# A change to a kernel

A Trainium2 kernel in raw Bass. Each change is traced through the code before it is run; then its result is given, and at the end why.

## The inputs

From the reference program:

~~~python
kernel_name = 'mk_adaln_d1_jaxref_r4_19ba95'
~~~

The reference program's inputs, by name, type and shape:

~~~text
L0_attn_u: float32 [2, 2048, 512]
L0_attn_W_in: float32 [2320, 512]
L0_attn_W_conv: float32 [1280, 1, 4]
L0_attn_b_conv: float32 [1280]
L0_attn_dt_bias: float32 [16]
L0_attn_A_log: float32 [16]
L0_attn_Dp: float32 [16]
L0_attn_norm_w: float32 [1024]
L0_attn_W_out: float32 [512, 1024]
L0_ffn_wq_gate: int32 [1408, 512]
L0_ffn_s_gate: float32 [1408]
L0_ffn_wq_up: int32 [1408, 512]
L0_ffn_s_up: float32 [1408]
L0_ffn_wq_down: int32 [512, 1408]
L0_ffn_s_down: float32 [512]
L0_c: float32 [2, 512]
L0_wmod: float32 [512, 3072]
~~~

## The kernel

This version passes the check below. Parts that the changes do not touch are left out, as marked.

~~~python
from contextlib import ExitStack
import concourse.bass as bass
from concourse import mybir
F32 = mybir.dt.float32
FR = mybir.dt.float32r
I32 = mybir.dt.int32
ALU = mybir.AluOpType
ACT = mybir.ActivationFunctionType
AX_X = mybir.AxisListType.X
P = 128
EPS = 1e-5
FLOOR = 0.25
# ... lines 13 to 16 left out
def before(n):
    return n - 1
def after(n):
    return n + 1
def wait(eng, sem, n, per, c):
    v = count(n, per, c)
    if v > 0:
        eng.wait_ge(sem, v)
# ... lines 25 to 30 left out
class Setup:
    ROWS = 3
    def __init__(self, nc, T, A, sem):
        self.nc, self.T, self.A = nc, T, A
        KD = T.D // P
# ... lines 36 to 38 left out
        self.mod_in = [[sem(f"mod_in{s}_{half}") for half in range(2)] for s in range(6)]
        self.silu_c_done, self.mod_done, self.mod_read, self.cols_done, self.cols_read = (
            sem(s) for s in ("silu_c_done", "mod_done", "mod_read", "cols_done", "cols_read"))
# ... lines 42 to 44 left out
        self.win_high, self.win_low, self.const_step = sem("win_high"), sem("win_low"), sem("const_step")
        self.a_done, self.a_ready, self.wout_scaled = sem("a_done"), sem("a_ready"), sem("wout_scaled")
        self.wout_high, self.wout_low = sem("wout_high"), sem("wout_low")
        flat = lambda t: t[:, :, :].rearrange("p a b -> p (a b)")
        block = lambda t, k, n: t[:, 0:k * n].rearrange("p (k n) -> p k n", n=n)
        self.stage = [(block(flat(A.siluz), KD, T.ZQ + T.H), 0, KD, Z, X0),
                      (block(flat(A.raw), KD, 5 * P), 0, KD, X0, X0 + 5 * P),
                      (block(flat(A.xc[1]), KD, 5 * P), 0, KD, X0 + 5 * P, X0 + 10 * P),
                      (block(A.S[0], 2, 4 * P), 0, 2, 0, 4 * P),
# ... lines 54 to 65 stand in the diff
        T, A = self.T, self.A
# ... lines 67 to 73 left out
        for row, src in ((A.dtb, T.dtb), (A.negA, T.alog), (A.Drow, T.Dp)):
            act.dma_start(row[:], src.rearrange("(a h) -> a h", a=1).broadcast_to([P, src.shape[0]])) \
# ... lines 76 to 88 stand in the diff
        with nc.allow_non_contiguous_dma(reason="columns of the condition"):
# ... lines 90 to 93 left out
        for i in range(len(self.stage)):
# ... lines 95 to 109 stand in the diff
        step = self.const_step
# ... lines 111 to 120 left out
            nc.gpsimd.memset(A.tail[b][:], 0.0).then_inc(step, 1)
# ... lines 122 to 129 stand in the diff
        buf, k0, k1, n0, n1 = self.stage[i]
        act.wait_ge(self.win_in[i], 16)
        self.nc.scalar.activation(self.A.Whi[:, k0:k1, n0:n1], buf, ACT.Copy).then_inc(self.win_high, 1)
    def low(self, dve, i):
        A = self.A
        buf, k0, k1, n0, n1 = self.stage[i]
# ... lines 136 to 144 left out
        nc, A = self.nc, self.A
# ... lines 146 to 156 left out
        self.nc.scalar.activation(self.A.negA[:], self.A.negA[:], ACT.Exp).then_inc(self.a_done, 1)
# ... lines 158 to 167 stand in the diff
        A, KH = self.A, len(self.wo_stage)
        for k in range(self.T.DI // P - KH):
# ... lines 170 to 178 stand in the diff
                .then_inc(self.wout_low, 1)
    def read_params(self, dve):
        nc, T, A = self.nc, self.T, self.A
# ... lines 182 to 197 left out
        nc, A = self.nc, self.A
# ... lines 199 to 222 left out
        T, A = self.T, self.A
        self.nc.vector.tensor_tensor(T.gate2c[:], T.gate2c[:], A.sdown.unsqueeze(2).broadcast_to([P, T.D // P, 2]),
                                     ALU.mult).then_inc(self.gate_step, 1)
    def tensor(self, pe, transpose_ln):
# ... lines 227 to 233 left out
        pe.wait_ge(self.win_low, 1)
    def section(self, pe, s):
        KD = self.T.D // P
        if s >= 2:
            pe.wait_ge(self.mod_read, s - 1)
# ... lines 239 to 245 stand in the diff
        A = self.A
# ... lines 247 to 251 left out
        for k in range(self.T.D // P):
            mm = self.nc.tensor.transpose(self.cols[s][:, k, :], self.mod_rows[s % 2][:, k * P:(k + 1) * P],
                                          A.ident[0:2, 0:2])
        mm.then_inc(self.cols_done, 1)
    def turn_params(self, pe):
        T, A = self.T, self.A
# ... lines 258 to 261 left out
        for k in range(4):
            mm = self.nc.tensor.transpose(self.turned[:, r + k * m:r + (k + 1) * m], w[:, k, :], A.ident[0:m, 0:m])
        mm.then_inc(self.param_turned, 1)
    def gate_rows(self, pe):
        A = self.A
        for b in range(2):
            pe.wait_ge(self.spread_done, b + 1)
            pe.wait_ge(self.mod_read, 5 + b)
            for k in range(self.T.D // P):
                mm = self.nc.tensor.matmul(A.psum[5 + b][:, k * P:(k + 1) * P], A.gsp[b][:, k, :], A.ident[:],
                                           start=True, stop=True)
            mm.then_inc(self.rows_done, 1)
# ... lines 274 to 280 stand in the diff
    HH = H // 2
    W = HH * HD
# ... lines 283 to 285 left out
    ZQ = T.ZQ
    Z = DI - ZQ
    sem = lambda name: ctx.enter_context(nc.semaphore(name))
    setup = Setup(nc, T, A, sem)
# ... lines 290 to 296 stand in the diff
    t_filled, t_emptied = sem("t_filled"), sem("t_emptied")
    yoff_done, ydiag_done, state_done = sem("yoff_done"), sem("ydiag_done"), sem("state_done")
    silu_done, siluq_done, e3_done, edt_done, decay_done, sq_done = (
        sem(s) for s in ("silu_done", "siluq_done", "e3_done", "edt_done", "decay_done", "sq_done"))
    stats_step, normed, split, softplus_step, sums_step = (
        sem(s) for s in ("stats_step", "normed", "split", "softplus_step", "sums_step"))
    conv_even, conv_odd = sem("conv_even"), sem("conv_odd")
    tail_step, diff_done, G_masked, M_done, Xdec_done = (
        sem(s) for s in ("tail_step", "diff_done", "G_masked", "M_done", "Xdec_done"))
    yoff_read, ydiag_read, S_step = sem("yoff_read"), sem("ydiag_read"), sem("S_step")
    rstd_step, XD_done, y_summed, gate_z, gated, rs_step, out_step = (
        sem(s) for s in ("rstd_step", "XD_done", "y_summed", "gate_z", "gated", "rs_step", "out_step"))
    accs, tps = A.psum[0:2], A.psum[2:4]
    small, yoff, ydiag, state = A.psum[4:8]
# ... lines 311 to 314 left out
    gT, Wo = (A.gThi, A.gTlo), (A.Wohi, A.Wolo)
# ... lines 316 to 336 left out
    def t_wait(eng, sem_, n, key, back):
        r, off, m = t_slot(n, key)
        wait(eng, sem_, m, T_USES, off + r + back)
        return tps[(r + off) % 2 if n != N else 0]
    block = ctx.enter_context(nc.Block())
    def turns(prologue, first, turn):
        prologue()
        first()
# ... lines 345 to 355 left out
    def has_before(n):
        return n != 0
# ... lines 358 to 360 left out
    def _(sp):
# ... lines 362 to 383 left out
        def load_resid(u, b, c):
# ... lines 385 to 387 left out
                wait(sp, x1_out[NC - 1], u, 16, 0)
# ... lines 389 to 394 stand in the diff
                load_wq(n, -1)
            if has_next(n):
# ... lines 397 to 419 stand in the diff
                        load_wq(n, 1)
# ... lines 421 to 427 stand in the diff
                    wait(sp, out_step, u, 2 * NC, 2 * (c + 1))
                    sp.dma_start(rows(x1_d, 1 - b, u, c), A.xr[:]).then_inc(x1_out[c], 16)
                    if c == 0:
                        load_resid(u, b, 1)
            if n == N - 1:
                t_wait(sp, t_filled, n, ("ln", 1), 1)
# ... lines 434 to 494 left out
    def _(act):
# ... lines 496 to 553 left out
        def evac_x(n, u, c):
            for f in range(2):
                ps = t_wait(act, t_filled, n, ("x", c, f), 1)
                if f == 0:
                    wait(act, ydiag_done, u, 2 * NC, 2 * c)
# ... lines 559 to 561 left out
                nc.scalar.activation(A.X[:, f * W:(f + 1) * W], ps[:, 0:W], ACT.Copy).then_inc(t_emptied, 1)
        def evac_B(n, u, c):
# ... lines 564 to 581 stand in the diff
            wait(act, Xdec_done, u, NC, 0)
            wait(act, yoff_read, u, 2 * NC, 0)
# ... lines 584 to 590 stand in the diff
            nc.scalar.activation(A.sp[1][:], A.sp[1][:], ACT.Exp).then_inc(edt_done, 1)
        def square(u, c):
            wait(act, gated, u, NC, c + 1)
            wait(act, rs_step, u, 2 * NC, 2 * c + 2 - 2 * NC)
            nc.scalar.activation(A.XD[:], A.yt[:], ACT.Square, accum_out=A.ssq[:, c:c + 1]).then_inc(sq_done, 1)
# ... lines 596 to 600 left out
        def first():
# ... lines 602 to 632 left out
# ... lines 633 to 639 stand in the diff
# ... lines 640 to 646 left out
            exp_decay(n, 0, 0)
            widen_second(n)
# ... lines 649 to 656 stand in the diff
            own, bef, nxt = has_own(n), has_before(n), has_next(n)
# ... lines 658 to 669 left out
            if own:
                silu_q(n, b)
                evac_tile(n, b, 3)
# ... lines 673 to 678 stand in the diff
            if bef:
                evac_B(n, u, 1)
            if own:
                evac_tile(n, b, 5)
                silu_tile(n, b, 1)
# ... lines 684 to 690 stand in the diff
# ... lines 691 to 695 left out
            if own:
# ... lines 697 to 700 left out
# ... lines 701 to 707 stand in the diff
# ... lines 708 to 714 left out
            if own:
# ... lines 716 to 720 left out
                exp_decay(n, 0, 0)
# ... lines 722 to 724 left out
# ... lines 725 to 732 stand in the diff
            evac_x(n, u, 0)
            ff.silu_gate(act, 0, 1)
# ... lines 735 to 750 stand in the diff
# ... lines 751 to 755 left out
    def _(dve):
# ... lines 757 to 831 left out
        def sums(n):
            wait(dve, cs_done, n, 1, 1)
            wait(dve, e3_done, n, 1, 0)
            wait(dve, cs_out, n, 16, 0)
            wait(dve, diff_done, n, 2 * NC, 0)
            nc.vector.tensor_copy(A.s3[:, 0:2 * NC * H], small[:, 0:2 * NC * H]).then_inc(sums_step, 1)
            wait(dve, sums_step, n, 3, 1)
            nc.vector.tensor_tensor(A.s3[:, 2 * NC * H:3 * NC * H], A.s3[:, NC * H:2 * NC * H],
# ... lines 840 to 850 stand in the diff
            wait(dve, G_done, u, 1, 1)
            wait(dve, M_done, u, 2 * NC, 0)
            nc.vector.tensor_tensor(A.Gm[:], small[:, 0:NC * P].rearrange("p (c l) -> p c l", c=NC),
                                    A.triu[:].unsqueeze(1).broadcast_to([P, NC, P]), ALU.mult).then_inc(G_masked, 1)
        def scores(u, c, f):
# ... lines 856 to 862 stand in the diff
            o = kind * NC * H + c * H + f * HH
            return A.e3[:, o:o + HH].unsqueeze(2).broadcast_to([P, HH, HD])
        def heads(x, f):
            return x[:, f * W:(f + 1) * W].rearrange("p (h d) -> p h d", h=HH)
        def decay_X(n, u, c):
            t_wait(dve, t_emptied, n, ("x", c, 1), 1)
# ... lines 869 to 876 left out
        def read_yoff(n, u, b, c, f):
            wait(dve, yoff_done, u, 2 * NC, 2 * c + f + 1)
            if f == 0:
# ... lines 880 to 884 left out
                wait(dve, e3_done, u, 1, 1)
                if u == 0 and c == 0:
                    dve.wait_ge(setup.const_step, 11)
            nc.vector.tensor_tensor(heads(A.yt, f), yoff[:, 0:W].rearrange("p (h d) -> p h d", h=HH), e3(0, c, f),
                                    ALU.mult).then_inc(yoff_read, 1)
        def decay_S(u, b, c, f):
            if u != N - 1 or c == 0:
                wait(dve, yoff_done, u, 2 * NC, 2 * c + f + 1)
                nc.vector.tensor_tensor(heads(A.S[1 - b], f), heads(A.S[1 - b], f), e3(1, c, f),
                                        ALU.mult).then_inc(S_step, 1)
        def read_ydiag(u, c, f):
            wait(dve, ydiag_done, u, 2 * NC, 2 * c + f + 1)
            wait(dve, XD_done, u, NC, c + 1)
            nc.vector.tensor_tensor(A.XD[:, f * W:(f + 1) * W], ydiag[:, 0:W], A.XD[:, f * W:(f + 1) * W],
                                    ALU.add).then_inc(ydiag_read, 1)
        def gate(n, u, b, c):
            wait(dve, yoff_read, u, 2 * NC, 2 * c + 2)
            wait(dve, ydiag_read, u, 2 * NC, 2 * c + 2)
            nc.vector.tensor_tensor(A.yt[:], A.yt[:], A.XD[:], ALU.add).then_inc(y_summed, 1)
            wait(dve, y_summed, u, NC, c + 1)
            a_wait(dve, a_emptied, u, ("z", 2 * c + 1), 1)
            nc.vector.tensor_tensor(A.yt[:, 0:Z], A.yt[:, 0:Z], A.siluz[:, c, :], ALU.mult).then_inc(gate_z, 1)
            wait(dve, siluq_done, u, 1, 1)
            nc.vector.tensor_tensor(A.yt[:, Z:], A.yt[:, Z:], A.zdt[1 - b][:, c, 0:ZQ], ALU.mult).then_inc(gated, 1)
            wait(dve, gate_z, u, NC, c + 1)
        def read_state(u, b, c, f):
            wait(dve, state_done, u, 2 * NC, 2 * c + f + 1)
# ... lines 912 to 922 stand in the diff
# ... lines 923 to 931 left out
        def first():
# ... lines 933 to 995 left out
# ... lines 996 to 1007 stand in the diff
            own, bef, nxt = has_own(n), has_before(n), has_next(n)
            if bef:
                mask_G(u)
                scores(u, 0, 0)
                read_yoff(n, u, b, 0, 0)
                scores(u, 0, 1)
                read_yoff(n, u, b, 0, 1)
                decay_S(u, b, 0, 0)
                decay_S(u, b, 0, 1)
# ... lines 1017 to 1024 stand in the diff
                conv(n, b, 0, 2)
                conv(n, b, 1, 0)
            if bef:
                decay_X(n, u, 0)
                read_ydiag(u, 0, 1)
            if own:
                softplus(n, 0)
# ... lines 1032 to 1037 stand in the diff
                conv(n, b, 2, 1)
# ... lines 1039 to 1056 left out
            if own:
                softplus(n, 9)
# ... lines 1059 to 1068 stand in the diff
                softplus(n, 14)
# ... lines 1070 to 1076 left out
            if own:
# ... lines 1078 to 1081 left out
                conv(n, b, 5, 2)
                conv(n, b, 6, 1)
                conv(n, b, 7, 0)
            if bef:
                read_ydiag(u, 1, 0)
            conv(n, b, 7, 1)
            if own:
                conv(n, b, 6, 2)
                sums(n)
                conv(n, b, 7, 2)
            if bef:
                read_yoff(n, u, b, 1, 1)
                decay_S(u, b, 1, 1)
                read_ydiag(u, 1, 1)
                decay_X(n, u, 1)
                gate(n, u, b, 1)
            if nxt:
# ... lines 1099 to 1104 left out
# ... lines 1105 to 1111 stand in the diff
            if bef:
                read_state(u, b, 1, 0)
            if own:
                conv(n, b, 9, 1)
# ... lines 1116 to 1122 stand in the diff
                split_h(after(n), n, 0)
                split_h(after(n), n, 1)
# ... lines 1125 to 1131 stand in the diff
            scores(u, 0, 0)
            ff.read_rows(dve)
            ff.hidden(dve, 0, 0)
            scores(u, 0, 1)
            read_yoff(n, u, b, 0, 0)
            decay_S(u, b, 0, 0)
            read_yoff(n, u, b, 0, 1)
            decay_S(u, b, 0, 1)
            read_ydiag(u, 0, 0)
            ff.hidden(dve, 0, 1)
            decay_X(n, u, 0)
            read_ydiag(u, 0, 1)
# ... lines 1144 to 1156 stand in the diff
            read_yoff(n, u, b, 1, 1)
            decay_S(u, b, 1, 1)
            read_ydiag(u, 1, 1)
            gate(n, u, b, 1)
# ... lines 1161 to 1167 stand in the diff
            ff.norm(dve, 1, 0)
# ... lines 1169 to 1174 left out
    @block.tensor
    def _(pe):
# ... lines 1177 to 1182 stand in the diff
                    for q in range(2):
                        k = 2 * j + q
                        mm = nc.tensor.transpose(ps[:, q * SC + c * P:q * SC + (c + 1) * P],
                                                 A.xl[c][:, k * P:(k + 1) * P], A.ident[:])
                mm.then_inc(t_filled, 1)
        def product(out, pairs, parts):
            last = len(pairs) * len(parts) - 1
            i = 0
            for wp, ap in parts:
                for lhs, rhs in pairs:
                    mm = nc.tensor.matmul(out, lhs(wp, ap), rhs(wp, ap), start=(i == 0), stop=(i == last))
# ... lines 1194 to 1253 left out
        def y_off(u, b, c, f):
# ... lines 1255 to 1261 left out
            if c:
                wait(pe, S_step, u, 4 * NC, 4 * c)
            else:
                wait(pe, S_step, before(u), 4 * NC, 0)
            nc.tensor.matmul(yoff[:, 0:W], A.xc[1 - b][:, MX - 1, s], A.S[1 - b][:, f * W:(f + 1) * W],
                             start=True, stop=True).then_inc(yoff_done, 1)
        def y_diag(n, u, c, f):
            wait(pe, M_done, u, 2 * NC, 2 * c + f + 1)
            t_wait(pe, t_emptied, n, ("x", c, f), 1)
            wait(pe, ydiag_read, u, 2 * NC, 2 * c + f)
            for h in range(HH):
# ... lines 1273 to 1279 stand in the diff
        def states(n, u, c, f):
            wait(pe, Xdec_done, u, NC, c + 1)
            t_wait(pe, t_emptied, n, ("x", c, 2), 1)
            if f:
                wait(pe, S_step, u, 4 * NC, 4 * c + 3)
            else:
                wait(pe, S_step, u, 4 * NC, 4 * c)
            nc.tensor.matmul(state[:, 0:W], A.Btok[:], A.X[:, f * W:(f + 1) * W],
                             start=True, stop=True).then_inc(state_done, 1)
        def transpose_g(n, u, c):
            wait(pe, gated, u, NC, c + 1)
# ... lines 1291 to 1307 stand in the diff
            if n != N:
                ps = a_wait(pe, a_emptied, n, ("out", c), -1)
            elif c == 0:
                wait(pe, S_step, u, 4 * NC, 4)
# ... lines 1312 to 1317 left out
            for k in range(KI - KH):
                mm = nc.tensor.matmul(ps[:], A.gT[:, k, :], A.Wo[:, k, :], start=False, stop=(k == KI - KH - 1))
# ... lines 1320 to 1353 left out
        def turn(n, b):
# ... lines 1355 to 1364 left out
                project_zdt(n, 1)
            if bef:
                y_off(u, b, 0, 1)
                y_diag(n, u, 0, 0)
            if own:
                project_tile(n, 0)
                project_tile(n, 1)
            if bef:
                y_diag(n, u, 0, 1)
            if own:
                project_tile(n, 2)
            if bef:
                transpose_B(n, u, b, 0)
# ... lines 1378 to 1395 left out
                project_tile(n, 7)
            if bef:
                y_off(u, b, 1, 0)
                y_diag(n, u, 1, 0)
            if own:
                cumulate(n)
                project_tile(n, 8)
            if bef:
                project_out(n, u, 0)
            if own:
                project_tile(n, 9)
            if bef:
                y_off(u, b, 1, 1)
                y_diag(n, u, 1, 1)
            if own:
                project_z(n, 0)
                project_z(n, 1)
# ... lines 1413 to 1463 left out
class FeedForward:
    TURNS = [(0, 0, 256), (0, 256, 256)] + \
# ... lines 1466 to 1469 left out
        self.nc, self.T, self.B = nc, T, B
        self.KD, self.KH = T.D // P, T.HID // P
        self.N = len(self.TURNS)
        self.NC = [size // P for _, _, size in self.TURNS]
# ... lines 1474 to 1477 left out
        self.t_filled, self.t_emptied = sem("ff_t_filled"), sem("ff_t_emptied")
# ... lines 1479 to 1493 left out
    def hidden_tile(self, t, part, m):
        B, KH = self.B, self.KH
        if t == 0:
            return B.hidhi[:, :, :].rearrange("p m s -> p (m s)")[:, (part * KH + m) * 256:(part * KH + m + 1) * 256]
        return (B.hidhi, B.hidlo)[part][:, m, 0:self.TURNS[t][2]]
# ... lines 1499 to 1505 stand in the diff
        wg_d, wu_d = (w.rearrange("(k p n) -> p k n", p=P, n=T.HID) for w in w_flat[0:2])
        wd_d = w_flat[2].rearrange("(k p n) -> p k n", p=P, n=T.D)
        for g, (m0, m1) in enumerate(self.HID_GROUPS):
# ... lines 1509 to 1514 stand in the diff
        for c in range(self.NC[t]):
            wait(sp, self.t_filled, t - 2, self.KD, self.KD)
            sp.dma_start(self.B.xl[c][:], self.rows_of(self.T.x1, t, c)).then_inc(self.x_in[c], 16)
    def sync(self, sp):
        B, T = self.B, self.T
# ... lines 1520 to 1559 left out
    def evac_ln(self, act, t, tiles):
        T, B, KD = self.T, self.B, self.KD
# ... lines 1562 to 1569 left out
    def scalar(self, act):
        KD = self.KD
# ... lines 1572 to 1596 left out
        nc, B, KD, size = self.nc, self.B, self.KD, self.TURNS[t][2]
# ... lines 1598 to 1687 left out
        nc, B, KD, KH = self.nc, self.B, self.KD, self.KH
# ... lines 1689 to 1734 left out
def adaln_block(nc, T):
    T.D, T.DI, T.CD, T.H, T.HD, T.S, T.HID = 512, 1024, 1280, 16, 64, 2048, 1408
    T.NIN = T.DI + T.CD + T.H
    T.SC, T.SC2 = 256, 512
    T.ZQ = 256
    KD, KI, MX, KH = T.D // P, T.DI // P, T.CD // P, T.HID // P
    NC = T.SC // P
    T.x1 = nc.dram_tensor("x1_scratch", [2, T.S, T.D], F32, kind="Internal").ap()
    T.wf = nc.dram_tensor("widened_scratch", list(T.wq.shape), F32, kind="Internal").ap()
    T.cs_d = nc.dram_tensor("sums_scratch", [NC, T.H, P], F32, kind="Internal").ap()
    with ExitStack() as outer:
        def sb(ctx, name, shape, dt=F32):
            return ctx.enter_context(nc.sbuf_tensor(name, shape, dt))
        psum = [outer.enter_context(nc.psum_tensor(f"bank{i}", [P, 512], F32)) for i in range(8)]
        T.modc = sb(outer, "modc", [P, 4, KD, 2])
        T.neg_half = sb(outer, "neg_half", [P, 1])
        T.gate2c, T.wtop = sb(outer, "gate2_cols", [P, KD, 2]), sb(outer, "wtop", [P, 1])
        T.params = sb(outer, "params", [P, MX + KI + 2 * KH + KD])
        T.sgate, T.sup = T.params[:, MX + KI:MX + KI + KH], T.params[:, MX + KI + KH:MX + KI + 2 * KH]
# ... lines 1754 to 1757 left out
        T.gate_row = [sb(outer, f"gate_row{b}", [P, T.D]) for b in range(2)]
        with ExitStack() as ctx:
# ... lines 1760 to 1763 left out
            xc0, S0 = sb(ctx, "xBC0", [P, MX, T.SC]), sb(ctx, "state0", [P, T.DI])
            zdt0 = sb(ctx, "z_dt0", [P, NC, T.ZQ + T.H])
# ... lines 1766 to 1773 stand in the diff
# ... lines 1774 to 1784 left out
            A.siluz = sb(ctx, "silu_z", [P, NC, T.DI - T.ZQ])
            A.zdt = [zdt0, sb(ctx, "z_dt1", [P, NC, T.ZQ + T.H])]
            A.sp = [sb(ctx, f"softplus{j}", [P, NC, T.H]) for j in range(6)]
# ... lines 1788 to 1800 stand in the diff
# ... lines 1801 to 1824 left out
def kernel(**inputs):
# ... lines 1826 to 1830 left out
    def put(name, a):
        a = np.ascontiguousarray(a)
        arrays[name] = a
        return nc.dram_tensor(name, a.shape, mybir.dt.from_np(a.dtype), kind="ExternalInput").ap()
    T = Tensors()
    T.x = put("x", inputs["L0_attn_u"])
# ... lines 1837 to 1839 left out
    T.winT = put("W_inT", np.concatenate([w_in[:, :di], w_in[:, -h:], w_in[:, di:-h]], axis=1))
    T.woutT = put("W_outT", np.asarray(inputs["L0_attn_W_out"]).T)
    T.wconv = put("W_conv", inputs["L0_attn_W_conv"])
    T.bconv = put("b_conv", inputs["L0_attn_b_conv"])
    T.dtb = put("dt_bias_in", inputs["L0_attn_dt_bias"])
    T.alog = put("A_log", inputs["L0_attn_A_log"])
    T.Dp = put("Dp", inputs["L0_attn_Dp"])
    T.normw = put("norm_w", inputs["L0_attn_norm_w"])
    wq = [np.ascontiguousarray(np.asarray(inputs[f"L0_ffn_wq_{w}"]).T).reshape(-1, 512) for w in ("gate", "up", "down")]
    T.wq = put("wqT", np.concatenate(wq, axis=0))
    T.sgate_in = put("s_gate", inputs["L0_ffn_s_gate"])
    T.sup_in = put("s_up", inputs["L0_ffn_s_up"])
    T.sdown = put("s_down", inputs["L0_ffn_s_down"])
    T.cT = put("cT_in", np.asarray(inputs["L0_c"]).T)
    T.wmod = put("w_mod", inputs["L0_wmod"])
    T.out = nc.dram_tensor("out", inputs["L0_attn_u"].shape, F32, kind="ExternalOutput").ap()
# ... lines 1856 to 1858 left out
~~~

## The check

Each version is built for the chip and then run in the instruction-level simulator with its race detector on. The run must end, and the outputs must be finite and agree with the reference within bounds. A version can fail by a data race, a semaphore race, a deadlock, NaN or inf, wrong values, a read of memory that it has not written, or a refusal by the build. The simulator fills memory that was never written with NaN and refuses most reads of bytes that still belong to an earlier tile.

## Change 1, to the kernel above

~~~diff
--- before.py
+++ after.py
@@ -54,12 +54,16 @@
                       (block(A.S[1], 2, 4 * P), 2, 4, 0, 4 * P),
                       (block(A.yt, KD, Z - 4 * P), 0, KD, 4 * P, Z)]
         self.win_in = [sem(f"win_in{i}") for i in range(len(self.stage))]
-        self.wm = [block(flat(t), KD, T.D) for t in (A.L[0], A.L[1], A.L[0], A.L[1], A.Wo, A.xc[1])]
+        L, xc, half = [flat(t) for t in A.L], [flat(t) for t in A.xc], 2 * T.D
+        pair = lambda a, b: (block(a, 2, T.D), block(b, 2, T.D))
+        self.wm = [pair(*L), pair(xc[0], xc[0][:, half:2 * half]), pair(*L), pair(*L),
+                   pair(xc[1], xc[1][:, half:2 * half]), pair(*A.S)]
         self.mod_bank = [A.psum[5 + s % 2][0:2, :] for s in range(6)]
-        self.mod_rows = [flat(A.gT)[0:2, :], A.XD[0:2, 0:T.D]]
+        self.mod_rows = [flat(A.zdt[1])[0:2, 0:T.D], A.XD[0:2, 0:T.D]]
         self.cols = [A.psum[7][:, 2 * KD * s:2 * KD * (s + 1)].rearrange("p (k b) -> p k b", b=2) for s in range(6)]
         self.gates = {2: A.gate1c, 5: T.gate2c}
-        self.wo_stage = [A.ob[:], A.xr[:], A.yt[:, 0:T.D], A.yt[:, T.D:2 * T.D]]
+        self.wo_stage = [A.ob[:], A.xr[:], A.yt[:, 0:T.D], A.yt[:, T.D:2 * T.D],
+                         L[0][:, 0:T.D], L[0][:, T.D:2 * T.D], L[1][:, 0:T.D]]
         self.prow, self.wrow = flat(A.Gm)[:, 0:P], A.X[:, 0:4 * P]
         self.turned = A.psum[4]
     def load_params(self, act):
@@ -76,13 +80,13 @@
                 .then_inc(self.row_in, 16)
     def sync(self, sp, load_x):
         nc, T, A = self.nc, self.T, self.A
-        KH = T.DI // P // 2
+        KH = len(self.wo_stage)
         w_mod = T.wmod.rearrange("(k p) (s n) -> s p k n", p=P, s=6)
         w_in = T.winT.rearrange("(k p) n -> p k n", p=P)
         def section(s):
             for half in range(2):
                 k = slice(2 * half, 2 * half + 2)
-                sp.dma_start(self.wm[s][:, k, :], w_mod[s][:, k, :]).then_inc(self.mod_in[s][half], 16)
+                sp.dma_start(self.wm[s][half], w_mod[s][:, k, :]).then_inc(self.mod_in[s][half], 16)
         def win(i):
             buf, k0, k1, n0, n1 = self.stage[i]
             sp.dma_start(buf, w_in[:, k0:k1, n0:n1]).then_inc(self.win_in[i], 16)
@@ -95,15 +99,16 @@
             win(i)
         for s in range(2, 6):
             if s < 4:
-                sp.wait_ge(self.mod_done, s - 1)
-            elif s == 5:
-                sp.wait_ge(self.win_low, 3)
+                sp.wait_ge(self.mod_done, 2 * s - 3)
+            else:
+                sp.wait_ge(self.win_low, 2 * s - 5)
             section(s)
         for k in range(KH):
             if k == 2:
                 sp.wait_ge(self.win_low, len(self.stage))
+            elif k == 4:
+                sp.wait_ge(self.mod_done, 4)
             sp.dma_start(self.wo_stage[k], T.woutT[k * P:(k + 1) * P, :]).then_inc(self.wout_in, 16)
-        sp.wait_ge(self.mod_done, 5)
         sp.dma_start(A.Wo[:], T.woutT[KH * P:, :].rearrange("(k p) n -> p k n", p=P)).then_inc(self.wout_in, 16)
     def gpsimd(self, pool, rstd):
         nc, T, A = self.nc, self.T, self.A
@@ -122,8 +127,8 @@
         rstd()
         pool.wait_ge(self.win_low, 2)
         nc.gpsimd.memset(A.raw[:, :, 0:3], 0.0).then_inc(step, 1)
+        pool.wait_ge(self.mod_done, 6)
         for b in range(2):
-            pool.wait_ge(self.win_low, 4 + b)
             nc.gpsimd.memset(A.S[b][:], 0.0).then_inc(step, 1)
         pool.wait_ge(self.row_in, 16 * self.ROWS)
     def high(self, act, i):
@@ -158,10 +163,11 @@
     def read_gate_row(self, act, b):
         act.wait_ge(self.rows_done, b + 1)
         self.nc.scalar.activation(self.T.gate_row[b][:], self.A.psum[5 + b][:], ACT.Copy).then_inc(self.rows_read, 1)
-    def wout_hi(self, act):
+    def wout_hi(self, act, k0, k1):
         A = self.A
         act.wait_ge(self.wout_in, 16 * (len(self.wo_stage) + 1))
-        for k, w in enumerate(self.wo_stage):
+        for k in range(k0, k1):
+            w = self.wo_stage[k]
             self.nc.scalar.activation(A.Wohi[:, k, :], w, ACT.Identity, scale=A.normw[:, k:k + 1]) \
                 .then_inc(self.wout_high, 1)
     def wout_scale(self, act):
@@ -170,9 +176,10 @@
             w = A.Wo[:, k, :]
             self.nc.scalar.activation(w, w, ACT.Identity, scale=A.normw[:, KH + k:KH + k + 1]) \
                 .then_inc(self.wout_scaled, 1)
-    def wout_lo(self, dve):
+    def wout_lo(self, dve, k0, k1):
         A = self.A
-        for k, w in enumerate(self.wo_stage):
+        for k in range(k0, k1):
+            w = self.wo_stage[k]
             dve.wait_ge(self.wout_high, k + 1)
             self.nc.vector.scalar_tensor_tensor(A.Wolo[:, k, :], w, A.normw[:, k:k + 1],
                                                 A.Wohi[:, k, :].bitcast(F32), ALU.mult, ALU.subtract) \
@@ -239,7 +246,7 @@
         for k in range(KD):
             if k % 2 == 0:
                 pe.wait_ge(self.mod_in[s][k // 2], 16)
-            mm = self.nc.tensor.matmul(self.mod_bank[s], self.A.sc[:, k, :], self.wm[s][:, k, :],
+            mm = self.nc.tensor.matmul(self.mod_bank[s], self.A.sc[:, k, :], self.wm[s][k // 2][:, k % 2, :],
                                        start=(k == 0), stop=(k == KD - 1))
         mm.then_inc(self.mod_done, 1)
     def turn_cols(self, pe, s):
@@ -274,7 +281,7 @@
 def mixer_stage(nc, T, A, ff, ctx):
     D, DI, H, HD = T.D, T.DI, T.H, T.HD
     KD, KI = D // P, DI // P
-    KH = KI // 2
+    KH = KI - 1
     MX = T.CD // P
     SC, NC = T.SC, T.SC // P
     N = 2 * T.S // SC
@@ -290,7 +297,7 @@
     resid_in, cs_out = sem("resid_in"), sem("cs_out")
     wq_in, wq_out, widened, measured, top_step = (
         sem(s) for s in ("wq_in", "wq_out", "widened", "measured", "top_step"))
-    ghi_done, glo_done = sem("ghi_done"), sem("glo_done")
+    glo_done = sem("glo_done")
     x_in, cs_in, x1_out = ([sem(f"{s}{c}") for c in range(NC)] for s in ("x_in", "cs_in", "x1_out"))
     cs_done, G_done = sem("cs_done"), sem("G_done")
     a_filled, a_emptied = sem("a_filled"), sem("a_emptied")
@@ -389,6 +396,16 @@
             if u == 0 and c == 0:
                 sp.wait_ge(setup.wout_low, KI // 2)
             sp.dma_start(A.xr[:], rows(x_d, 1 - b, u, c)).then_inc(resid_in, 16)
+        def load_sums(u, c, f):
+            if c:
+                wait(sp, ydiag_done, u, 2 * NC, f + 1)
+            elif u:
+                wait(sp, ydiag_done, before(u), 2 * NC, 2 + f + 1)
+            else:
+                sp.wait_ge(setup.wout_low, KH)
+            sp.dma_start(A.L[f][:].rearrange("p h l -> p (h l)"),
+                         T.cs_d[c, f * HH:(f + 1) * HH].rearrange("h l -> (h l)").rearrange("(a x) -> a x", a=1)
+                         .broadcast_to([P, HH * P])).then_inc(cs_in[f], 16)
         def turn(n, b):
             u = before(n)
             if n in EXTRA:
@@ -397,23 +414,21 @@
                 load_x(after(n), 1 - b)
             if has_before(n):
                 load_resid(u, b, 0)
+            if has_before(n) and n != N:
+                for f in range(2):
+                    load_sums(u, 1, f)
             if n in EXTRA:
                 store_wq(n, -1)
             if has_own(n):
                 load_wq(n, 0)
                 wait(sp, sums_step, n, 3, 3)
-                for c in range(NC):
-                    wait(sp, cs_in[c], u, 16, 16)
+                for f in range(2):
+                    wait(sp, cs_in[f], u, 16 * NC, 16 * NC)
                 sp.dma_start(T.cs_d.rearrange("c h l -> (c h) l"), A.csT[:]).then_inc(cs_out, 16)
                 wait(sp, cs_out, n, 16, 16)
             for c in range(NC):
-                if n == 0:
-                    sp.wait_ge(setup.mod_done, 3 + c)
                 if has_own(n):
-                    wait(sp, ydiag_done, u, 2 * NC, 2 * (c + 1))
-                    sp.dma_start(A.L[c][:].rearrange("p h l -> p (h l)"),
-                                 T.cs_d[c].rearrange("h l -> (h l)").rearrange("(a x) -> a x", a=1)
-                                 .broadcast_to([P, H * P])).then_inc(cs_in[c], 16)
+                    load_sums(n, 0, c)
                     if c == 0:
                         store_wq(n, 0)
                     elif n != N - 1:
@@ -421,7 +436,7 @@
                     else:
                         a_wait(sp, a_filled, n, ("z", 3), 1)
                         sp.wait_ge(wq_out, NWQ * 16)
-                        ff.load_weights(sp)
+                        ff.load_weights(sp, lambda f: load_sums(n, 1, f))
                 if c == 1 and has_own(n) and n != N - 1:
                     store_wq(n, 1)
                 if has_before(n):
@@ -564,18 +579,18 @@
             ps = t_wait(act, t_filled, n, ("x", c, 2), 1)
             wait(act, state_done, u, 2 * NC, 2 * c)
             nc.scalar.activation(A.Btok[:], ps[:, 0:P], ACT.Copy).then_inc(t_emptied, 1)
-        def evac_g(n, u, c):
-            ps = t_wait(act, t_filled, n, ("g", c, 0), 1)
+        def evac_g(n, u, c, f):
+            ps = t_wait(act, t_filled, n, ("g", c, f), 1)
             if c:
                 a_wait(act, a_filled, n, ("out", 0), 1)
             elif u != 0:
                 a_wait(act, a_filled, u, ("out", 1), 1)
-            nc.scalar.activation(A.gThi[:, :, :].rearrange("p k t -> p (k t)"), ps[:, 0:W], ACT.Copy) \
-                .then_inc(ghi_done, 1)
-            ps = t_wait(act, t_filled, n, ("g", c, 1), 1)
-            wait(act, glo_done, u, NC, c + 1)
-            nc.scalar.activation(A.gT[:, :, :].rearrange("p k t -> p (k t)"), ps[:, 0:W], ACT.Copy) \
-                .then_inc(t_emptied, 2)
+            k0, k1 = 4 * f, min(4 * f + 4, KH)
+            last = nc.scalar.activation(A.gThi[:, k0:k1, :].rearrange("p k t -> p (k t)"),
+                                        ps[:, 0:(k1 - k0) * P], ACT.Copy)
+            if f:
+                last = nc.scalar.activation(A.gT[:, 0, :], ps[:, (k1 - k0) * P:W], ACT.Copy)
+            last.then_inc(t_emptied, 1)
         def exp_sums(u):
             wait(act, sums_step, u, 3, 3)
             wait(act, S_step, u, 4 * NC, 0)
@@ -584,7 +599,7 @@
             nc.scalar.activation(A.e3[:], A.s3[:], ACT.Exp).then_inc(e3_done, 1)
         def exp_decay(u, c, f):
             wait(act, diff_done, u, 2 * NC, 2 * c + f + 1)
-            x = A.L[c][:, f * HH:(f + 1) * HH, :]
+            x = A.L[f][:]
             nc.scalar.activation(x, x, ACT.Exp).then_inc(decay_done, 1)
         def exp_dt(n):
             wait(act, softplus_step, n, SP_STEPS, 2)
@@ -633,7 +648,8 @@
             silu_tile(n, b, 5)
             setup.wout_scale(act)
             silu_z(n, 0)
-            setup.wout_hi(act)
+            setup.wout_hi(act, 0, 4)
+            setup.wout_hi(act, 4, KH)
             setup.read_gate_row(act, 0)
             silu_tile(n, b, 6)
             silu_z(n, 1)
@@ -649,8 +665,6 @@
             exp_decay(n, 0, 1)
             setup.read_gate_row(act, 1)
             exp_sums(n)
-            exp_decay(n, 1, 0)
-            exp_decay(n, 1, 1)
             measure_second(n)
         def turn(n, b):
             u = before(n)
@@ -673,6 +687,8 @@
                 evac_tile(n, b, 4)
                 silu_tile(n, b, 0)
             if bef:
+                exp_decay(u, 1, 0)
+                exp_decay(u, 1, 1)
                 evac_x(n, u, 1)
             if own:
                 measure_extra(n)
@@ -684,7 +700,8 @@
                 silu_tile(n, b, 2)
                 evac_tile(n, b, 6)
             if bef:
-                evac_g(n, u, 0)
+                evac_g(n, u, 0, 0)
+                evac_g(n, u, 0, 1)
             if own:
                 evac_tile(n, b, 7)
             if bef:
@@ -701,7 +718,8 @@
                 silu_tile(n, b, 3)
                 silu_z(n, 1)
             if bef:
-                evac_g(n, u, 1)
+                evac_g(n, u, 1, 0)
+                evac_g(n, u, 1, 1)
             if own:
                 silu_tile(n, b, 4)
                 silu_z(n, 2)
@@ -725,8 +743,6 @@
             if own:
                 exp_decay(n, 0, 1)
                 measure_second(n)
-                exp_decay(n, 1, 0)
-                exp_decay(n, 1, 1)
         def drain():
             n, u = N, N - 1
             ff.silu_gate(act, 0, 0)
@@ -735,16 +751,20 @@
             ff.silu_gate(act, 0, 2)
             evac_B(n, u, 0)
             ff.silu_gate(act, 0, 3)
+            exp_decay(u, 1, 0)
             evac_x(n, u, 1)
-            evac_g(n, u, 0)
+            evac_g(n, u, 0, 0)
+            evac_g(n, u, 0, 1)
             square(u, 0)
+            exp_decay(u, 1, 1)
             ff.silu_gate(act, 0, 4)
             ff.silu_gate(act, 0, 5)
             ff.silu_gate(act, 0, 6)
             scale_out(n, u, 0)
             ff.silu_gate(act, 0, 7)
             ff.silu_gate(act, 0, 8)
-            evac_g(n, u, 1)
+            evac_g(n, u, 1, 0)
+            evac_g(n, u, 1, 1)
             square(u, 1)
             ff.silu_gate(act, 0, 9)
             ff.silu_gate(act, 0, 10)
@@ -840,11 +860,11 @@
                                     A.s3[:, 0:NC * H], ALU.subtract).then_inc(sums_step, 1)
             nc.vector.tensor_copy(A.csT[:], small[0:NC * H, 2 * P:3 * P]).then_inc(sums_step, 1)
         def diff(u, c, f):
-            if f == 0:
-                wait(dve, cs_in[c], u, 16, 16)
-                wait(dve, sums_step, u, 3, 3)
-            for h in range(f * HH, (f + 1) * HH):
-                last = nc.vector.tensor_scalar(A.L[c][:, h, :], A.L[c][:, h, :], A.s3[:, c * H + h:c * H + h + 1],
+            wait(dve, cs_in[f], u, 16 * NC, 16 * (c + 1))
+            wait(dve, sums_step, u, 3, 3)
+            for h in range(HH):
+                g = c * H + f * HH + h
+                last = nc.vector.tensor_scalar(A.L[f][:, h, :], A.L[f][:, h, :], A.s3[:, g:g + 1],
                                                0.0, ALU.subtract, ALU.min)
             last.then_inc(diff_done, 1)
         def mask_G(u):
@@ -856,7 +876,7 @@
             if c == 0 and f == 0:
                 wait(dve, G_masked, u, 1, 1)
             wait(dve, decay_done, u, 2 * NC, 2 * c + f + 1)
-            x = A.L[c][:, f * HH:(f + 1) * HH, :]
+            x = A.L[f][:]
             nc.vector.tensor_tensor(x, x, A.Gm[:, c, :].unsqueeze(1).broadcast_to([P, HH, P]), ALU.mult) \
                 .then_inc(M_done, 1)
         def e3(kind, c, f):
@@ -912,11 +932,11 @@
             wait(dve, S_step, u, 4 * NC, 4 * c + 2)
             s = A.S[1 - b][:, f * W:(f + 1) * W]
             nc.vector.tensor_tensor(s, state[:, 0:W], s, ALU.add).then_inc(S_step, 1)
-        def low_g(n, u, c):
-            wait(dve, ghi_done, u, NC, c + 1)
-            ps = t_wait(dve, t_filled, n, ("g", c, 0), 1)
-            nc.vector.tensor_tensor(A.gTlo[:, :, :].rearrange("p k t -> p (k t)"), ps[:, 0:W],
-                                    A.gThi[:, :, :].rearrange("p k t -> p (k t)").bitcast(F32),
+        def low_g(n, u, c, f):
+            ps = t_wait(dve, t_emptied, n, ("g", c, f), 1)
+            k0, k1 = 4 * f, min(4 * f + 4, KH)
+            nc.vector.tensor_tensor(A.gTlo[:, k0:k1, :].rearrange("p k t -> p (k t)"), ps[:, 0:(k1 - k0) * P],
+                                    A.gThi[:, k0:k1, :].rearrange("p k t -> p (k t)").bitcast(F32),
                                     ALU.subtract).then_inc(glo_done, 1)
         def top_square(n):
             if n == N - 1:
@@ -996,12 +1016,11 @@
             conv(n, b, 8, 2)
             tails(n, b)
             setup.scale_gate(dve)
+            setup.wout_lo(dve, 0, 4)
+            setup.wout_lo(dve, 4, KH)
             diff(n, 0, 0)
             diff(n, 0, 1)
-            diff(n, 1, 0)
-            diff(n, 1, 1)
             split_h(after(n), n, 0)
-            setup.wout_lo(dve)
             split_h(after(n), n, 1)
         def turn(n, b):
             u = before(n)
@@ -1017,8 +1036,6 @@
                 read_ydiag(u, 0, 0)
             if own:
                 dt_first(n, b)
-            if bef:
-                scores(u, 1, 0)
             if own:
                 conv(n, b, 0, 0)
                 conv(n, b, 0, 1)
@@ -1032,6 +1049,8 @@
             if bef:
                 gate(n, u, b, 0)
                 read_state(u, b, 0, 0)
+                diff(u, 1, 0)
+                diff(u, 1, 1)
             if own:
                 conv(n, b, 2, 0)
                 conv(n, b, 1, 1)
@@ -1059,10 +1078,12 @@
                 softplus(n, 10)
                 softplus(n, 11)
             if bef:
-                low_g(n, u, 0)
+                low_g(n, u, 0, 0)
+                low_g(n, u, 0, 1)
             if own:
                 softplus(n, 12)
             if bef:
+                scores(u, 1, 0)
                 scores(u, 1, 1)
             if own:
                 softplus(n, 13)
@@ -1105,7 +1126,8 @@
             if own:
                 top_square(n)
             if bef:
-                low_g(n, u, 1)
+                low_g(n, u, 1, 0)
+                low_g(n, u, 1, 1)
             if own:
                 conv(n, b, 9, 0)
                 conv(n, b, 8, 2)
@@ -1116,7 +1138,6 @@
                 diff(n, 0, 0)
                 diff(n, 0, 1)
                 conv(n, b, 9, 2)
-                diff(n, 1, 0)
             if bef:
                 read_state(u, b, 1, 1)
             if nxt:
@@ -1125,7 +1146,6 @@
             if own:
                 tails(n, b)
                 exact_flag(n)
-                diff(n, 1, 1)
         def drain():
             n, u, b = N, N - 1, 0
             mask_G(u)
@@ -1144,13 +1164,16 @@
             gate(n, u, b, 0)
             ff.hidden(dve, 0, 2)
             read_state(u, b, 0, 0)
+            diff(u, 1, 0)
             scores(u, 1, 0)
             ff.hidden(dve, 0, 3)
-            low_g(n, u, 0)
+            low_g(n, u, 0, 0)
+            low_g(n, u, 0, 1)
             read_state(u, b, 0, 1)
             read_yoff(n, u, b, 1, 0)
             decay_S(u, b, 1, 0)
             ff.hidden(dve, 0, 4)
+            diff(u, 1, 1)
             scores(u, 1, 1)
             read_ydiag(u, 1, 0)
             ff.hidden(dve, 0, 5)
@@ -1161,7 +1184,8 @@
             ff.hidden(dve, 0, 6)
             ff.hidden(dve, 0, 7)
             ff.hidden(dve, 0, 8)
-            low_g(n, u, 1)
+            low_g(n, u, 1, 0)
+            low_g(n, u, 1, 1)
             ff.stats(dve, 1, 0)
             ff.stats(dve, 1, 1)
             ff.hidden(dve, 0, 9)
@@ -1177,6 +1201,7 @@
         def transpose_ln(n, turn_n):
             for j in range(2):
                 ps = t_wait(pe, t_emptied, turn_n, ("ln", j), -1)
+                wait(pe, glo_done, before(turn_n), 2 * NC, 2 * NC - 1 + j if turn_n > 0 else 0)
                 for c in range(NC):
                     if j == 0:
                         wait(pe, normed, n, NC, c + 1)
@@ -1273,7 +1298,7 @@
                 g = f * HH + h
                 for i in (0, P // 2):
                     s = slice(i, i + P // 2)
-                    mm = nc.tensor.matmul(ydiag[s, h * HD:(h + 1) * HD], A.L[c][:, g, s],
+                    mm = nc.tensor.matmul(ydiag[s, h * HD:(h + 1) * HD], A.L[f][:, h, s],
                                           A.X[:, g * HD:(g + 1) * HD], start=True, stop=True,
                                           tile_position=(0, i))
             mm.then_inc(ydiag_done, 1)
@@ -1291,17 +1316,17 @@
             for f in range(2):
                 if n != N:
                     ps = t_wait(pe, t_emptied, n, ("g", c, f), -1)
-                elif f == 0:
-                    ps = t_wait(pe, t_emptied, n, ("g", c, 0), 0)
+                    wait(pe, glo_done, u, 2 * NC, 2 * c + f - 1 if c else 0)
                 else:
-                    wait(pe, glo_done, u, NC, c + 1)
+                    ps = t_wait(pe, t_emptied, n, ("g", c, f), 0)
+                    wait(pe, glo_done, u, 2 * NC, 2 * c + f)
                 for q in range(4):
                     k = 4 * f + q
                     mm = nc.tensor.transpose(ps[:, q * P:(q + 1) * P], A.yt[:, k * P:(k + 1) * P], A.ident[:])
                 mm.then_inc(t_filled, 1)
         def project_out(n, u, c):
             t_wait(pe, t_emptied, n, ("g", c, 1), 1)
-            wait(pe, glo_done, u, NC, c + 1)
+            wait(pe, glo_done, u, 2 * NC, 2 * c + 2)
             if n == 1:
                 pe.wait_ge(setup.wout_scaled, KI - KH)
                 pe.wait_ge(setup.wout_low, KH)
@@ -1499,7 +1524,7 @@
     def rows_of(self, tensor, t, c):
         b, start, _ = self.TURNS[t]
         return tensor[b][start + c * P:start + (c + 1) * P, :]
-    def load_weights(self, sp):
+    def load_weights(self, sp, load_sums):
         T, B = self.T, self.B
         w_rows = T.wf.shape[0] // 3
         w_flat = [T.wf[j * w_rows:(j + 1) * w_rows, :].rearrange("a b -> (a b)") for j in range(3)]
@@ -1509,6 +1534,8 @@
             s = slice(m0 * P, m1 * P)
             for w, src in ((B.Wg, wg_d), (B.Wu, wu_d)):
                 sp.dma_start(w[:, :, s].bitcast(F32), src[:, :, s]).then_inc(self.hid_w_in[g], 16)
+            if g >= 2:
+                load_sums(g - 2)
         for g, (m0, m1) in enumerate(self.DOWN_GROUPS):
             sp.dma_start(B.Wd[:, m0:m1, :].bitcast(F32), wd_d[:, m0:m1, :]).then_inc(self.down_w_in[g], 16)
     def load_x(self, sp, t):
@@ -1766,8 +1793,8 @@
             A.xl = [sb(ctx, f"x_tile{c}", [P, T.D]) for c in range(NC)]
             A.wst = sb(ctx, "wq_rows", [P, 512])
             A.triu, A.ones = sb(ctx, "triu", [P, P]), sb(ctx, "ones", [P, P])
-            A.Wohi, A.Wolo = (sb(ctx, s, [P, KI // 2, T.D], FR) for s in ("W_out_high", "W_out_low"))
-            A.Wo = sb(ctx, "W_out", [P, KI - KI // 2, T.D])
+            A.Wohi, A.Wolo = (sb(ctx, s, [P, KI - 1, T.D], FR) for s in ("W_out_high", "W_out_low"))
+            A.Wo = sb(ctx, "W_out", [P, 1, T.D])
             A.cT, A.sc = sb(ctx, "cT", [P, KD, 2]), sb(ctx, "silu_c", [P, KD, 2])
             A.wconv, A.bconv = sb(ctx, "wconv", [P, MX, 4]), T.params[:, 0:MX]
             A.normw, A.sdown = T.params[:, MX:MX + KI], T.params[:, MX + KI + 2 * KH:MX + KI + 2 * KH + KD]
@@ -1788,13 +1815,13 @@
             A.a = sb(ctx, "dtA", [P, NC, T.H])
             A.s3, A.e3 = sb(ctx, "sums", [P, 3 * NC * T.H]), sb(ctx, "exp_sums", [P, 3 * NC * T.H])
             A.csT = sb(ctx, "sumsT", [NC * T.H, P])
-            A.L = [sb(ctx, f"decay{c}", [P, T.H, P]) for c in range(NC)]
+            A.L = [sb(ctx, f"decay{f}", [P, T.H // 2, P]) for f in range(2)]
             A.Gm = sb(ctx, "G_masked", [P, NC, P])
             A.X, A.XD = sb(ctx, "X", [P, T.DI]), sb(ctx, "X_D", [P, T.DI])
             A.Btok = sb(ctx, "B_rows", [P, P])
             A.yt = sb(ctx, "y", [P, T.DI])
-            A.gThi, A.gTlo = (sb(ctx, s, [P, KI // 2, P], FR) for s in ("gT_high", "gT_low"))
-            A.gT = sb(ctx, "gT", [P, KI - KI // 2, P])
+            A.gThi, A.gTlo = (sb(ctx, s, [P, KI - 1, P], FR) for s in ("gT_high", "gT_low"))
+            A.gT = sb(ctx, "gT", [P, 1, P])
             A.S = [S0, sb(ctx, "state1", [P, T.DI])]
             A.gsp = [A.X[:, b * T.D:(b + 1) * T.D].rearrange("p (k j) -> p k j", k=KD) for b in range(2)]
             A.hThi, A.hTlo = sb(ctx, "h_high", [P, KD, T.SC], FR), sb(ctx, "h_low", [P, KD, T.SC], FR)
~~~

### Trace

1. The hunks in order.
- Setup staging: `wm` becomes pairs over `L`, `xc[0]`, `xc[1]` and `S`. `mod_rows[0]` moves to `zdt[1]`. `wo_stage` grows to 7.
- `sync`: new waits on `mod_done` and `win_low`, and the wait before the `Wo` load goes.
- `gpsimd`: the `S` memsets wait for `mod_done` 6.
- `wout_hi`/`wout_lo` take ranges, and `section` indexes the pairs.
- Mixer `KH` goes 4 to 7, and `ghi_done` goes.
- `load_sums` fills `L[f]` per half, counted by `cs_in[f]`.
- `evac_g`/`low_g` work per half.
- `diff`, `exp_decay` and `scores` of chunk 1 move into the next turn or the drain.
- `transpose_ln`, `transpose_g` and `project_out` get new `glo_done` counts, and `y_diag` reads `L[f]`.
- `load_weights` calls `load_sums`. Tiles are resized.

2. Space per partition: `L` -8192, `Wohi`/`Wolo` +12288, `Wo` -6144, `gThi`/`gTlo` +3072, `gT` -1536. The net is -512 bytes, so growth is not a concern.

3. Does staging fit? Flat `L[f]` is 8*128 = 1024 floats, one `block(a, 2, 512)`. Flat `xc[0]` is 2560, and the second half ends at 2048. `zdt[1]` flat is 2*272 = 544, at least 512. `S` is 1024. All shapes fit.

4. Staging reuse. Section 2 overwrites section 0's `L` after `mod_done` 2*2-3 = 1. Section 3 overwrites section 2 after 3. Section 4 takes `xc[1]` after `win_low` 3, which covers stage 2. Section 5 takes `S` after `win_low` 5, which covers stages 3 and 4. `wo_stage[4..6]` reuse `L` after `mod_done` 4. The `S` memset follows `mod_done` 6. Each previous reader is covered.

5. `wout_in` reaches 16*8 = 128, and `wout_hi` waits for 16*(7+1) = 128. `wout_scale` prints no wait of its own; the lines that order it are left out. The first `load_sums(0, 0, f)` waits for `wout_low` 7, and `wout_lo` now precedes `diff(n, 0, 0)` on VectorE. That start closes.

6. `load_sums` counts. For c=1 the wait is u*4+f+1, which is `y_diag(u, 0, f)`. For c=0 it is (u-1)*4+2+f+1, which is `y_diag(u-1, 1, f)`. `diff` waits for `cs_in[f]` at u*32+16*(c+1). The DRAM scratch is rewritten after u*32+32 on both semaphores; at n=0 this is 0. No load can be overtaken by its rewrite.

7. PSUM under `low_g`. VectorE now reads both g halves after `t_emptied`. Is a bank refilled too early? The ACT order gives B1, g00, g01, g10, g11, ln0, ln1. g10 waits for `glo_done` 4u+1, g11 for 4u+2, ln0 for 4u+3, ln1 for 4u+4. Each names the `low_g` two uses earlier. In the drain one bank serves all, and `4u + 2*c + f` covers the preceding half. ACT and VectorE reads of one half are kept apart by `t_emptied`, so no collision is left here.

8. `evac_g` with f=1 issues two activations and increments only on the second. The Trainium skill's PSUM page calls ScalarE's queue strict FIFO, so the increment of the later one covers the earlier. The split copies k 4..6 to `gThi` and columns 384:512 to `gT[:, 0]`.

9. Steady turn. VectorE reaches `diff(u, 1, *)` after `read_ydiag(u, 0, 1)`, so the load's condition on `ydiag_done` is already met. ACT meets `exp_decay(u, 1, *)` after `silu_tile(n, b, 0)`. `scores(u, 1, 0)` now follows `low_g(n, u, 0, 1)`. PE must issue `transpose_g(0)` before `y_diag(1, 0)`; lines 1378 to 1395 are left out, but the printed tail up to `project_out(n, u, 0)` has no `transpose_g`, so it lies before. No cycle shows in the printed part.

10. Last weights load. At n=N-1 `load_weights` blocks SP at g=2 until `y_diag(N-1, 0, 0)`, in the drain. `HID_GROUPS` is left out; the calls need exactly four groups. The drain's early `scores(u, 0, 0)` needs nothing printed after this point on SP.

11. Drain, first moved pair. ACT: `ff.silu_gate(act, 0, 3)`, `exp_decay(u, 1, 0)`. VectorE: `ff.hidden(dve, 0, 2)`, `read_state`, `diff(u, 1, 0)`, `scores(u, 1, 0)`, `ff.hidden(dve, 0, 3)`. `diff(u, 1, 0)` needs only gates up to 2, which ACT issued earlier. This pair can proceed.

12. Drain, second moved pair. ACT issues `square(u, 0)`, `exp_decay(u, 1, 1)`, `ff.silu_gate(act, 0, 4)`. VectorE issues `ff.hidden(dve, 0, 4)`, `diff(u, 1, 1)`, `scores(u, 1, 1)`. Can both advance? `exp_decay(u, 1, 1)` waits for `diff_done` at 4u+2*1+1+1 = 4u+4, which only `diff(u, 1, 1)` supplies: each of the four `diff` calls gives one increment. `diff(u, 1, 1)` stands behind `ff.hidden(dve, 0, 4)`. The hidden tile 4 is the gated product, so it takes the SiLU of gate tile 4, produced by `ff.silu_gate(act, 0, 4)`. That stands behind `exp_decay(u, 1, 1)`.

13. Could another path break the loop? The body of `FeedForward.hidden` is left out, but both calls run through the same tile indices from 0 upwards, and a gated feed-forward product of tile 4 cannot exist before its activated gate. Both queues are in order, so neither blocked instruction is passed. The loop is ACT `exp_decay(1,1)` to VectorE `diff(1,1)` to VectorE `hidden(0,4)` to ACT `silu_gate(0,4)` to ACT `exp_decay(1,1)`. It has no timing condition.

14. Weighing. Staging, counts and PSUM reuse close on the printed lines; the hidden wait for `wout_scale` and the group count stay open. The cycle in the drain holds on every schedule and sits before any output of the last chunk. The forecast is that instructions wait on each other for ever.

Verdict before the run: it deadlocks (chance of passing: 7 in 100).

### Result

The version deadlocked.

~~~text
DeadlockException: Deadlock detected!
simulate(): machine quiescent with 11 timeline(s) still parked — deadlock:
  Core 0: DVE waits for ACT, ACT waits for DVE.
  The program has branches, so an instruction said to be still to come may never run.
  Core 0: DVE is stuck at I-9218 (EventSemaphore, just before kernel.py:1644): gate_read (Sem114) is 4 and must be >= 5. ACT I-4423 (Activation, kernel.py:1585) would add 1, but comes 3 instructions after I-4420, where ACT is stuck; 94 more instructions would add to it.
  Core 0: ACT is stuck at I-4420 (Activation, kernel.py:603): diff_done (Sem211) is 63 and must be >= 64. DVE I-9233 (TensorScalarPtr, kernel.py:867) would add 1, but comes 12 instructions after I-9218, where DVE is stuck.
  Core 0: PL is stuck at I-1437 (TensorScalarPtr, kernel.py:1567): ff_stats_step (Sem116) is 0 and must be >= 2. DVE I-9290 (BNStats, kernel.py:1615) would add 1, but comes 43 instructions after I-9218, where DVE is stuck; 59 more instructions would add to it.
  Core 0: SP is stuck at I-644 (D
~~~

## Trying a fix

Step 12 found this loop. DVE's wait for `gate_read` 5 is the one in `ff.hidden(dve, 0, 4)`; ACT's wait for `diff_done` 64 is `exp_decay(u, 1, 1)` at u = 15. `silu_gate` 4 must precede that exponential. The SP line is cut.

~~~diff
--- before.py
+++ after.py
@@ -757,6 +757,6 @@
             evac_g(n, u, 0, 1)
             square(u, 0)
+            ff.silu_gate(act, 0, 4)
             exp_decay(u, 1, 1)
-            ff.silu_gate(act, 0, 4)
             ff.silu_gate(act, 0, 5)
             ff.silu_gate(act, 0, 6)
~~~

Gate tile 4 again follows `square(u, 0)` directly, as in the passing kernel, so `hidden` 4 can finish, then `diff(u, 1, 1)`, the exponential and `scores(u, 1, 1)`. Gate tile 5 stays behind the exponential, while `hidden` 5 stays behind those scores, so no new loop shows. No count or size changes. A fault later in the drain, or a race in left-out staging lines, could still have been hidden; that risk is moderate. Chance of passing: 85 in 100.

The patched version failed with a data race.

~~~text
RaceCondition: Single-core race (core 0)
WRITE(ff_branch0) without proper synchronization with prior op READ(x_resid) that updates x1_out1 to 256, but this WRITE only waited on x1_out1 >= 240. The prior op is SDMA packets on HWDGE queue of SP (qSPDynamicHW) engines 0,1,2,3,4,5,6,7,8,9,10,11,12,13,14,15 (#282 on engine 0).
Prior Instruction I-648 :  SP DMACopy wait:S[out_step]>=64 out=[dt.float32@x1_scratch_set+2031616:[[512, 128], [1, 512]]] in=[dt.float32@x_resid_set:[[512, 128], [1, 512]]] queue=qSPDynamicHW mode=Copy oob_is_err=True cce_op=AluOpType.bypass single_packet=False ant_dge_precooked=True  update:S[x1_out1]+=16
Current Instruction I-9319 : DVE TensorTensor wait:S[down_done]>=1 out=[dt.float32@ff_branch0_set:[[512, 128], [1, 512]]] in=[dt.float32@bank6_set:[[512, 128], [1, 512]], dt.float32@gate2_row0_set:[[512, 128], [1, 512]]] op=AluOpType.mult  update:S[down_read]++1
~~~

### A second try, on top of the first

The first fault is gone: the run passes the old loop, and a race that it hid now shows. At u = 15 SP's I-648 stores `A.xr` and raises `x1_out[1]` from 240 to 16*15+16 = 256. I-9319 on DVE writes `ff_branch0` on bytes of `x_resid`, and knows only 240, the count from `wait(sp, x1_out[NC - 1], u, 16, 0)` in the last residual load of chunk 0. The feed-forward placement is left out; likely the resized `Wohi`, `Wolo` and `Wo` tiles brought the two names onto shared bytes. A repair must make DVE wait for 256 before that write. A pad would rest on unseen placement; a wait does not. The end of the drain is the latest printed place, and it also covers later DVE writes there.

~~~diff
--- before.py
+++ after.py
@@ -1191,4 +1191,5 @@
             ff.hidden(dve, 0, 9)
             ff.norm(dve, 1, 0)
+            wait(dve, x1_out[NC - 1], u, 16, 16)
             ff.hidden(dve, 0, 10)
             ff.norm(dve, 1, 1)
~~~

The wait asks for 16*15+16 = 256, the total after the final store, so DVE's next writes follow its read. No size changes. The store needs `out_step` 64; if the left-out ACT, PE or Pool drain needs a later DVE instruction first, such as hidden tile 10, this wait closes a new loop. Another resized overlap, written by an engine other than DVE, may also still show. Both risks are real. Chance of passing: 62 in 100.

The patched version passed the check.

The run confirms the swap and that a wait for 256 removes the reported race; the patched version was not run on a chip. Both cure, and the patch keeps all of the change. That `silu_gate` 4 "must precede that exponential" is too strong: `diff(u, 1, 1)` ahead of `ff.hidden(dve, 0, 4)` would also open this loop. "A repair must make DVE wait" is too strong: bytes not shared would also do. The cause of the overlap and the "end of the drain", which has left-out lines after it, were guesses. Nor is the wait at the "latest printed place": `ff.hidden(dve, 0, 10)` and `ff.norm(dve, 1, 1)` are printed after it, and it holds them back too.

## Why change 1 failed

Two rules decide the case. In in-order queues, a wait must not stand ahead of an instruction that the other queue needs before it can supply the increment. The order of the ScalarE and VectorE queues comes from the Trainium skill's PSUM page. Before the change the lines were protected because both chunk-1 calls stood in `first()` or the previous turn, ahead of the drain's gate tiles.

The second fault has its own rule: a compute engine's write to bytes that an earlier DMA reads must be ordered after the completion of that DMA, and the count of the store before it says nothing of the last one. In the steady turns the next residual load supplies that wait on SP, but no residual load of the mixer follows the last store. What kept the feed-forward write apart from that store before the change is not in the printed lines. That the resized tiles moved the two onto shared bytes is likely, not shown.

The skill's page on hangs lists unsatisfiable semaphore waits as a cause, so a chip would hang on the first fault too; this was not run. On a chip the second could change the stored rows without any error.

The trace in hindsight. The forecast was right. Step 12 decided it and step 13 closed the loop; the message confirms both.

Step 11 is false in "needs only gates up to 2": `diff(u, 1, 0)` also waits for `cs_in[0]` at 15*32 + 32 = 512 and for `sums_step`. Its conclusion holds, since `diff_done` reached 63.

Step 1 is false for `scores`: the chunk-1 calls already stood in the next turn and in the drain, and `scores(u, 1, 0)` only moves later within the turn. The forecast does not rest on this.

Step 2 adds up correctly but treats size as a question of room alone. Resized tiles can also change which bytes the mixer and the feed-forward share, and no step compared those placements. The race of the second run lay outside the trace.

Steps 5, 9, 10 and 13 rested on left-out lines. The first message settles 13. The pass bears out the rest, the four groups of step 10 included: fewer would leave a `cs_in` count short, and more would index past the two halves.

To carry over. When a producer and its consumer on two in-order queues are moved into a drain interleaved with another stage, write both queues side by side. Check that no moved wait stands ahead of an instruction that the other queue needs before it can supply the increment. When tiles change size, check also which tiles of the next stage share bytes with them, and that the last transfer of the old stage on those bytes is waited for before the next stage writes them.
